# A change to a kernel

A Trainium2 kernel in Tile. Each change is traced through the code before it is run; then its result is given, and at the end why.

## The reference

~~~python
import numpy as np
import jax
import jax.numpy as jnp
def _softmax(x, axis=-1):
    return jax.nn.softmax(x, axis=axis)
def _gelu(x):
    return jax.nn.gelu(x, approximate=True)
def _silu(x):
    return jax.nn.silu(x)
def _sigmoid(x):
    return jax.nn.sigmoid(x)
def _layernorm(x, axis=-1, eps=1e-05):
    m = jnp.mean(x, axis=axis, keepdims=True)
    v = jnp.var(x, axis=axis, keepdims=True)
    return (x - m) / jnp.sqrt(v + eps)
def _scatter_add(tgt, idx, src, axis=0):
    return tgt.at[idx].add(src)
def _segment_sum(src, seg, n):
    return jax.ops.segment_sum(src, seg, n)
kernel_name = 'mk_macaron_d1_jaxref_r8_2f255a'
def setup_inputs(seed: int=0):
    np.random.seed(seed)
    _w = jnp.asarray
    def _L0_attn_setup():
        import jax, jax.numpy as jnp
        import numpy as np
        D_INNER = 256
        D_STATE = 16
        key = jax.random.key(seed)
        k1, k2 = jax.random.split(key)
        B, L = (4, 256)
        x = jax.random.normal(k1, (B, L, D_INNER), dtype=jnp.float32)
        A_init = jnp.arange(1, D_STATE + 1, dtype=jnp.float32)
        A_log = jnp.log(jnp.broadcast_to(A_init[None, :], (D_INNER, D_STATE)))
        D = jnp.ones((D_INNER,), dtype=jnp.float32)
        fan_in = D_INNER
        bound = 1.0 / np.sqrt(fan_in)
        W_xproj = jax.random.uniform(k2, (D_INNER + 2 * D_STATE, D_INNER), minval=-bound, maxval=bound, dtype=jnp.float32)
        return {'x': x, 'A_log': A_log, 'D': D, 'W_xproj': W_xproj}
    _L0_attn_in = _L0_attn_setup()
    def _L0_ffn_setup():
        import jax, jax.numpy as jnp
        import numpy as np
        E, TOPK, H, I, NSH = (8, 2, 256, 640, 2)
        B, S = (2, 128)
        key = jax.random.key(seed)
        ks = jax.random.split(key, 8)
        sc = 0.02
        return {'x': jax.random.normal(ks[0], (B, S, H), dtype=jnp.float32), 'w_router': jax.random.normal(ks[1], (E, H), dtype=jnp.float32), 'wg': jax.random.normal(ks[2], (E, I, H), dtype=jnp.float32) * sc, 'wu': jax.random.normal(ks[3], (E, I, H), dtype=jnp.float32) * sc, 'wd': jax.random.normal(ks[4], (E, H, I), dtype=jnp.float32) * sc, 'sg': jax.random.normal(ks[5], (NSH, I, H), dtype=jnp.float32) * sc, 'su': jax.random.normal(ks[6], (NSH, I, H), dtype=jnp.float32) * sc, 'sd': jax.random.normal(ks[7], (NSH, H, I), dtype=jnp.float32) * sc}
    _L0_ffn_in = _L0_ffn_setup()
    _d = {'L0_attn_x': _L0_attn_in['x'], 'L0_attn_A_log': _L0_attn_in['A_log'], 'L0_attn_D': _L0_attn_in['D'], 'L0_attn_W_xproj': _L0_attn_in['W_xproj'], 'L0_ffn_w_router': _L0_ffn_in['w_router'], 'L0_ffn_wg': _L0_ffn_in['wg'], 'L0_ffn_wu': _L0_ffn_in['wu'], 'L0_ffn_wd': _L0_ffn_in['wd'], 'L0_ffn_sg': _L0_ffn_in['sg'], 'L0_ffn_su': _L0_ffn_in['su'], 'L0_ffn_sd': _L0_ffn_in['sd']}
    _x0 = _d['L0_attn_x']
    _d['L0_attn_x'] = jax.random.normal(jax.random.fold_in(jax.random.key(seed), 1), (4, 256, 256), dtype=_x0.dtype)
    del _x0
    return _d
def reference(L0_attn_x, L0_attn_A_log, L0_attn_D, L0_attn_W_xproj, L0_ffn_w_router, L0_ffn_wg, L0_ffn_wu, L0_ffn_wd, L0_ffn_sg, L0_ffn_su, L0_ffn_sd):
    def _L0_attn_ref(x, A_log, D, W_xproj):
        import jax, jax.numpy as jnp
        import numpy as np
        D_INNER = 256
        D_STATE = 16
        Bsz, L, Dm = x.shape
        N = A_log.shape[1]
        x_proj = jnp.einsum('bld,ed->ble', x, W_xproj)
        dt = jax.nn.softplus(x_proj[..., :Dm])
        B_ssm = x_proj[..., Dm:Dm + N]
        C_ssm = x_proj[..., Dm + N:]
        A = -jnp.exp(A_log)
        def step(h, inp):
            x_t, dt_t, B_t, C_t = inp
            A_bar = jnp.exp(dt_t[..., None] * A)
            B_bar = dt_t[..., None] * B_t[:, None, :]
            h = A_bar * h + B_bar * x_t[..., None]
            y_t = jnp.einsum('bdn,bn->bd', h, C_t) + D * x_t
            return (h, y_t)
        xs = (jnp.swapaxes(x, 0, 1), jnp.swapaxes(dt, 0, 1), jnp.swapaxes(B_ssm, 0, 1), jnp.swapaxes(C_ssm, 0, 1))
        h0 = jnp.zeros((Bsz, Dm, N), dtype=x.dtype)
        _, ys = jax.lax.scan(step, h0, xs)
        return jnp.swapaxes(ys, 0, 1)
    def _L0_ffn_ref(x, w_router, wg, wu, wd, sg, su, sd):
        import jax, jax.numpy as jnp
        import numpy as np
        E, TOPK, H, I, NSH = (8, 2, 256, 640, 2)
        B, S = (2, 128)
        b, s, h = x.shape
        xt = x.reshape(-1, h)
        T = xt.shape[0]
        logits = jnp.einsum('th,eh->te', xt.astype(jnp.float32), w_router.astype(jnp.float32))
        scores = jax.nn.sigmoid(logits)
        topk_w, topk_i = jax.lax.top_k(scores, TOPK)
        topk_w = topk_w / jnp.sum(topk_w, axis=-1, keepdims=True)
        comb = jnp.zeros((T, E), dtype=xt.dtype)
        comb = comb.at[jnp.arange(T)[:, None], topk_i].add(topk_w.astype(xt.dtype))
        gate = jax.nn.silu(jnp.einsum('th,eih->tei', xt, wg))
        up = jnp.einsum('th,eih->tei', xt, wu)
        expert_out = jnp.einsum('tei,ehi->teh', gate * up, wd)
        out = jnp.einsum('te,teh->th', comb, expert_out)
        sgate = jax.nn.silu(jnp.einsum('th,jih->tji', xt, sg))
        sup = jnp.einsum('th,jih->tji', xt, su)
        out = out + jnp.einsum('tji,jhi->th', sgate * sup, sd)
        return out.reshape(b, s, h)
    x = L0_attn_x
    x = x + 0.5 * _L0_ffn_ref(_layernorm(x, axis=-1), L0_ffn_w_router, L0_ffn_wg, L0_ffn_wu, L0_ffn_wd, L0_ffn_sg, L0_ffn_su, L0_ffn_sd)
    x = x + _L0_attn_ref(_layernorm(x, axis=-1), L0_attn_A_log, L0_attn_D, L0_attn_W_xproj)
    x = x + 0.5 * _L0_ffn_ref(_layernorm(x, axis=-1), L0_ffn_w_router, L0_ffn_wg, L0_ffn_wu, L0_ffn_wd, L0_ffn_sg, L0_ffn_su, L0_ffn_sd)
    return x
_drawn_inputs = setup_inputs
def setup_inputs(seed=0):
    import zlib
    import numpy as np
    out = dict(_drawn_inputs(seed))
    spreads = {'L0_attn_D': (1.0, 0.2)}
    factors = {'L0_ffn_w_router': 4.585, 'L0_ffn_wg': 3.966, 'L0_ffn_wu': 3.882, 'L0_ffn_wd': 3.939}
    for name, (base, spread) in spreads.items():
        noise = np.random.default_rng([zlib.crc32(name.encode()), seed]).standard_normal(out[name].shape)
        drawn = base * np.exp(spread * noise) if base else spread * noise
        out[name] = jnp.asarray(drawn.astype(out[name].dtype))
    for name, factor in factors.items():
        out[name] = (out[name] * factor).astype(out[name].dtype)
    return out
~~~

## The kernel

This version passes the check below. Parts that the changes do not touch are left out, as marked.

~~~python
from contextlib import ExitStack, contextmanager
import concourse.bass as bass
import concourse.tile as tile
from concourse import mybir
from concourse.masks import make_identity
from concourse._compat import with_exitstack
F32 = mybir.dt.float32
F16 = mybir.dt.float16
I32 = mybir.dt.int32
AF = mybir.ActivationFunctionType
ALU = mybir.AluOpType
AX = mybir.AxisListType
PSUM = bass.MemoryType.PSUM
DRAM = bass.MemoryType.DRAM
P = 128
T = 1024
H = 256
E = 8
NSH = 2
I = 640
NI = I // P
G2 = 2 * I
NB = 4
NT = T // P
NS = 16
NMORE = (2 * T) // P - 1
NBLK = E + NMORE
ROW = 2 * H
SX = 2.0 ** 11
SW = 2.0 ** 8
SH = 2.0 ** 4
SGU = 1.0 / (SX * SW)
SHU = SH * SGU
SY = 0.5 / (SH * SW)
LMIN = -87.25
DPRE = 5
PLO = ()
LNACT = ()
BIG = 1.5 * P * 2.0 ** 23
S1N = 3
FIRST = (11, 4)
WIN = (40, 17, 17)
AHEAD = 4
FRONT = 2
LAG = 2
RGU = 5
YB = 1
MIX = (10, 10)
DS = 3, (3, 4)
DW = 1, (2, 2)
SB = (2, 3, 1, 1)
HB = 3
BB = 3
NAB = 2
NUSUAL = 12
ALIAS = {"kv": "r_gt", "hotb": "r_eq", "bs": "r_pr", "mp": "r_gt", "nbk": "r_gt"}
CHUNKS = ((0, 256), (512, 256), (1024, 128))
PASSES = ((0, 0), (0, 1), (1, 0))
def _drain(g):
    for _ in g:
        pass
def _interleave(*gens):
    live = [[g, n, 0] for g, n in gens]
    while live:
        best = min(live, key=lambda s: s[2] / s[1])
        try:
            next(best[0])
            best[2] += 1
        except StopIteration:
            live.remove(best)
@with_exitstack
def kernel_body(ctx: ExitStack, tc: tile.TileContext, x, wgu, wd, wr, wx, alog, dvec, out):
    nc = tc.nc
    pool = lambda name, bufs, **kw: ctx.enter_context(tc.tile_pool(name=name, bufs=bufs, **kw))
# ... lines 75 to 77 left out
    sm = pool("small", 2)
    dp = pool("dram", 1, space=DRAM)
    w_s = wp.tile([P, NSH, 3, 2, G2], F16, name="w_s")
    w_r = wp.tile([P, E, 3, 2, G2], F16, name="w_r")
    xa = cp.tile([P, NT, H], F32, name="xa")
    x_t = x.rearrange("b (t p) h -> p (b t) h", p=P)
    out_r = out.rearrange("b l h -> (b l) h")
    def region(i):
        return w_s[:, i] if i < NSH else w_r[:, i - NSH]
    LAST = NSH + E - 1
    def load_expert(i, last):
        e = E + i if i < NSH else i - NSH
        srcs = wgu[e, :, 0], wgu[e, :, 1], wd[e].rearrange("p c h -> p (c h)")
        view = lambda j, n: region(j)[:, n].rearrange("p a c -> p (a c)").bitcast(F32)
        raws = [view(i + 1, n) for n in range(3)] if i < LAST else [view(i, 1), view(i, 2), last]
        for n in range(3) if i < LAST else (2, 0, 1):
            nc.sync.dma_start(raws[n], srcs[n])
            yield
        raws_of[i] = raws
    raws_of = {}
    def split_expert(i):
        for n, raw in enumerate(raws_of[i]):
            hi, lo = region(i)[:, n, 0], region(i)[:, n, 1]
            if (i, n) in PLO:
                nc.scalar.activation(raw, raw, AF.Copy, scale=SW)
# ... lines 103 to 111 left out
    wr_sb = cp.tile([P, 2, E], F32, name="wr_sb")
# ... lines 113 to 116 left out
    a_neg = cp.tile([P, 2, NS], F32, name="a_neg")
    nc.sync.dma_start(a_neg, alog)
    id32 = cp.tile([P, P], F32, name="id32")
    make_identity(nc, id32)
    id16 = cp.tile([P, P], F16, name="id16")
    nc.vector.tensor_copy(id16, id32)
    mhalf = cp.tile([P, 2], F32, name="mhalf")
    nc.vector.memset(mhalf, -0.5)
    ones16 = cp.tile([P, P], F16, name="ones16")
    nc.vector.memset(ones16, 1.0)
    tri16 = cp.tile([P, P], F16, name="tri16")
# ... lines 128 to 130 left out
    low = cp.tile([P, E, E], F16, name="low")
# ... lines 132 to 134 left out
    def iota(shape, pattern, base, mult, name):
        t = cp.tile(shape, F32, name=name)
        nc.gpsimd.iota(t, pattern, base=base, channel_multiplier=mult, allow_small_or_imprecise_dtypes=True)
        return t
# ... lines 139 to 142 left out
    row = cp.tile([P, P], F16, name="row")
    nc.gpsimd.iota(row, [[-1, P]], base=0, channel_multiplier=0, allow_small_or_imprecise_dtypes=True)
    chain = cp.tile([P, E * NT], F16, name="chain")
    nc.vector.memset(chain, 1.0)
    nc.vector.memset(chain.rearrange("p (e t) -> p e t", t=NT)[:, :, 0:1], 0.0)
    ones8 = cp.tile([P, E], F32, name="ones8")
    nc.vector.memset(ones8, 1.0)
    vals = cp.tile([P, 2, NT, E], F32, name="vals")
    xs = [dp.tile([T, ROW], F16, name=f"xs{f}") for f in range(2)]
    acc = [dp.tile([T + P, H], F32, name=f"acc{f}") for f in range(2)]
    bc_d = [dp.tile([2 * NS, 256], F32, name=f"bc_d{b}") for b in range(NB)]
    def layernorm(b, tg, scale=1.0):
        xn = sm.tile([P, 2, H], F32, tag="xn", name=f"xn_{tg}{b}", bufs=1)
        st = sm.tile([P, 2, 6], F32, tag="lnst", name=f"lnst_{tg}{b}")
        mv = sm.tile([P, 2, 2], F32, tag="lnmv", name=f"lnmv_{tg}{b}")
        rs = sm.tile([P, 2], F32, tag="lnrs", name=f"lnrs_{tg}{b}")
# ... lines 159 to 163 left out
        if tg in LNACT:
            nb = sm.tile([P, 2], F32, tag="lnnb", name=f"lnnb_{tg}{b}")
# ... lines 166 to 174 left out
    def transpose32(bank, xn, tg, b):
        pt = bank(f"pt32_{tg}{b}")
        for k in range(2):
            for i in range(2):
                nc.tensor.transpose(pt[:, k * 256 + i * P:k * 256 + (i + 1) * P],
                                    xn[:, i, k * P:(k + 1) * P], id32)
        xnT = sm.tile([P, 2, 256], F32, tag="xnT", name=f"xnT_{tg}{b}")
        nc.scalar.activation(xnT.rearrange("p k l -> p (k l)"), pt, AF.Copy)
        return xnT
    def split_tokens(rows, xn):
        for i in range(2):
            nc.scalar.activation(rows[:, i, 0:H], xn[:, i], AF.Copy)
            nc.gpsimd.tensor_tensor(rows[:, i, H:2 * H], xn[:, i], rows[:, i, 0:H], ALU.subtract)
    def shared_xT(bank, rows, tg, b):
        pt = bank(f"pt16_{tg}{b}", F16, 1024)
        for hl in range(2):
            for k in range(2):
                for i in range(2):
                    o = (hl * 2 + k) * 256 + i * P
                    c = hl * H + k * P
                    nc.tensor.transpose(pt[:, o:o + P], rows[:, i, c:c + P], id16)
        xT = xtp.tile([P, 2, 2, 256], F16, tag="xT", name=f"xT_{tg}{b}")
        nc.scalar.activation(xT.rearrange("p a k l -> p (a k l)"), pt, AF.Copy)
        return xT
    def logits(lg, o, xnT):
        for i in range(2):
            for k in range(2):
                nc.tensor.matmul(lg[:, o + i * E:o + (i + 1) * E], xnT[:, k, i * P:(i + 1) * P], wr_sb[:, k],
                                 start=k == 0, stop=k == 1)
    def routing(rp, f):
        new = lambda shape, s, dt: rp.tile(shape, dt, tag=f"q_{s}", name=f"{s}{f}", bufs=1)
        q = {"cum": new([P, NT, E] if f else [P, E * NT], "cum", F16), "sel": new([P, 2, NT, E], "sel", F16),
             "kk": new([P, 2, NT], "kk", F32), "val": new([P, 2, NT, 3], "val", F16),
             "nrf": new([P, 2, NT], "nrf", F16), "first": new([P, 2, NT], "first", F16)}
        if f:
            nc.vector.memset(q["cum"][:, NT - 1], 0.0)
            q["last"] = q["cum"][:, NT - 1]
        else:
            q["last"] = q["cum"].rearrange("p (e t) -> p e t", t=NT)[:, :, NT - 1]
            q["head"] = q["cum"].rearrange("p (e t) -> p e t", t=NT)[:, :, 1]
        nc.vector.tensor_copy(q["val"][:, :, :, 0], tok1)
        return q
    def route(rp, bank, lg, q, f, t0, nt):
        nm = lambda s: f"{s}_{f}_{t0}"
        tmp = lambda shape, s, dt=F32: rp.tile(shape, dt, tag=f"r_{s}", name=nm(s), bufs=1)
        N = nt * E
# ... lines 221 to 224 left out
        nc.scalar.activation(ex, ex, AF.Exp, scale=-1.0 / SX)
# ... lines 226 to 288 left out
    def finalize(rp, bank, q, f):
        nm = lambda s: f"{s}_{f}"
        new = lambda shape, s, dt=F32: sm.tile(shape, dt, tag=f"z_{s}", name=nm(s), bufs=1)
        tmp = lambda shape, s, dt=F32: rp.tile(shape, dt, tag=ALIAS.get(s, f"z_{s}"), name=nm(s), bufs=1)
# ... lines 293 to 295 left out
            nc.tensor.matmul(cnt[:, E:2 * E], ones16, q["head"], start=True, stop=True)
        hots = []
        for a in range(2):
            hot = rp.tile([P, NT, P], F16, tag="hh", name=nm(f"hot{a}"), bufs=HB)
# ... lines 300 to 310 left out
        nb = tmp([P, E], "nb")
        nc.vector.tensor_reduce(nb, nbk, AX.X, ALU.add)
        end = tmp([P, E], "end")
        nc.vector.tensor_tensor_scan(end, ones8, nb, 0.0, ALU.mult, ALU.add)
        nc.vector.tensor_tensor(nb, end, nb, ALU.subtract)
        bs = tmp([P, 2 * NT, E], "bs")
        nc.vector.tensor_tensor(bs, q["sel"].rearrange("p a t e -> p (a t) e"),
                                nb[:, None].to_broadcast([P, 2 * NT, E]), ALU.mult)
        bk = tmp([P, 2 * NT], "bk")
        nc.vector.tensor_reduce(bk, bs, AX.X, ALU.add)
        nc.vector.scalar_tensor_tensor(bk, bk, float(P), q["kk"].rearrange("p a t -> p (a t)"), ALU.mult, ALU.add)
        full = [P, 2 * NT, NMORE]
        nc.vector.tensor_tensor(hot[:, :, E:], bk.unsqueeze(2).to_broadcast(full),
                                jblk[:, None].to_broadcast(full), ALU.is_equal)
        full = [P, 2 * NT, 3, NBLK]
        kv = tmp(full, "kv", F16)
        nc.vector.tensor_tensor(kv, hot[:, :, None].to_broadcast(full),
                                q["val"].rearrange("p a t c -> p (a t) c").unsqueeze(3).to_broadcast(full),
                                ALU.mult)
        pm = bank(nm("pm"))
        for i in range(2 * NT):
            nc.tensor.matmul(pm[:, :3 * NBLK], hots[i // NT][:, i % NT],
                             kv[:, i].rearrange("p c j -> p (c j)"), start=i == 0, stop=i == 2 * NT - 1)
        le = tmp([1, NMORE, E], "le")
        full = [1, NMORE, E]
        nc.vector.scalar_tensor_tensor(le, end[0:1, None, :].to_broadcast(full), float(P),
                                       jblk[0:1, :, None].to_broadcast(full), ALU.mult, ALU.is_lt)
        bef = tmp([1, NMORE], "bef")
        nc.vector.tensor_reduce(bef, le, AX.X, ALU.add)
        be = new([1, NMORE], "be", I32)
        nc.vector.tensor_scalar(be, bef, float(E - 1), None, ALU.min)
        mp = tmp([P, 3, NBLK], "mp")
        nc.vector.tensor_copy(mp.rearrange("p c j -> p (c j)"), pm[:, :3 * NBLK])
        src = new([P, NBLK], "src", I32)
        nc.vector.tensor_scalar(src, mp[:, 0], -1.0, 0.0, ALU.add, ALU.max)
        wt = new([P, NBLK], "wt")
        nc.vector.tensor_tensor(wt, mp[:, 1], mp[:, 2], ALU.add)
        nc.vector.tensor_scalar(wt, wt, SY / SX, None, ALU.mult)
        pad = tmp([P, NBLK], "pad")
        nc.vector.tensor_scalar(pad, mp[:, 0], 0.5, dump, ALU.is_lt, ALU.mult)
        dst = new([P, NBLK], "dst", I32)
        nc.vector.tensor_tensor(dst, pad, src, ALU.add)
        used = new([1, 1], "used", I32)
        if f == 0:
            over = tmp([1, 1], "over")
            nc.vector.tensor_reduce(over, cnt[0:1, E:2 * E], AX.X, ALU.max)
            nc.vector.tensor_scalar(over, over, P + 0.5, float(2 * NBLK), ALU.is_gt, ALU.mult)
            nc.vector.tensor_tensor(used, over, end[0:1, E - 1:E], ALU.add)
        else:
            nc.vector.tensor_copy(used, end[0:1, E - 1:E])
        return be, src, dst, wt, used
    def expert(e):
        return e if isinstance(e, int) else bass.ds(e, 1)
    def block_load(rp, bank, plan, f, j):
        xb = rp.tile([P, ROW], F16, tag="xb", name=f"xb_{f}{j}", bufs=4)
        nc.gpsimd.indirect_dma_start(xb, None, xs[f][:, :], bass.IndirectOffsetOnAxis(plan[1][:, j:j + 1], 0))
        return xb
    def block_front(rp, plan, f, j, xb):
        xbT = rp.tile([P, 4, P], F16, tag="xbT", name=f"xbT_{f}{j}", bufs=3)
        nc.sync.dma_start_transpose(xbT, xb)
        return xbT
    def block_up(rp, bank, f, j, ev, xbT, hs, c):
        c0, w = CHUNKS[c]
        gu = bank("gu", f"gu_{f}{j}{c}")
        n = 0
        for k in range(2):
            for xi, wi in PASSES:
                nc.tensor.matmul(gu[:, :2 * w], xbT[:, xi * 2 + k],
                                 w_r[:, expert(ev), k, wi, c0:c0 + 2 * w],
                                 start=n == 0, stop=n == 5)
                n += 1
        sg = rp.tile([P, 256], F32, tag="sg", name=f"sg_{f}{j}{c}")
        nc.scalar.activation(sg[:, :w], gu[:, :w], AF.Silu, scale=SGU)
        nc.vector.scalar_tensor_tensor(sg[:, :w], gu[:, w:2 * w], SHU, sg[:, :w], ALU.mult, ALU.mult)
        hi, lo = (hs[:, q * I + c0 // 2:q * I + c0 // 2 + w] for q in range(2))
        nc.scalar.activation(hi, sg[:, :w], AF.Copy)
        nc.vector.tensor_tensor(lo, sg[:, :w], hi, ALU.subtract)
    def block_turn(rp, f, j, hs):
        hT = rp.tile([P, 2 * NI, P], F16, tag="hT", name=f"hT_{f}{j}", bufs=3)
        nc.sync.dma_start_transpose(hT, hs)
        return hT
    def block_down(rp, bank, plan, f, j, ev, hT):
        py = bank("y", f"py_{f}{j}")
        for c in range(NI):
            nc.tensor.matmul(py, hT[:, c], w_r[:, expert(ev), 2, :, c * H:(c + 1) * H],
                             start=c == 0, stop=False)
            nc.tensor.matmul(py[:, :H], hT[:, NI + c], w_r[:, expert(ev), 2, 0, c * H:(c + 1) * H],
                             start=False, stop=c == NI - 1)
        yo = rp.tile([P, H], F32, tag="yo", name=f"yo_{f}{j}")
        nc.scalar.activation(yo, py[:, :H], AF.Copy, scale=plan[3][:, j:j + 1])
        nc.vector.scalar_tensor_tensor(yo, py[:, H:], plan[3][:, j:j + 1], yo, ALU.mult, ALU.add)
        nc.gpsimd.indirect_dma_start(acc[f][:, :], bass.IndirectOffsetOnAxis(plan[2][:, j:j + 1], 0), yo, None,
                                     compute_op=ALU.add)
    def preload(plan, f):
        x2 = sm.tile([P, FRONT, ROW], F16, tag="xn", name=f"xb_{f}", bufs=1)
        t2 = sm.tile([P, FRONT, 4, P], F16, tag="xnT", name=f"xbT_{f}")
        for j in range(FRONT):
            nc.gpsimd.indirect_dma_start(x2[:, j], None, xs[f][:, :],
                                         bass.IndirectOffsetOnAxis(plan[1][:, j:j + 1], 0))
            nc.sync.dma_start_transpose(t2[:, j], x2[:, j])
        return {j: t2[:, j] for j in range(FRONT)}
    def run_blocks(rp, bank, plan, f, j0, j1, pre):
        xb = {j: block_load(rp, bank, plan, f, j) for j in range(j0 + len(pre), min(j0 + AHEAD, j1))}
        xbT = dict(pre) or {j: block_front(rp, plan, f, j, xb.pop(j)) for j in range(j0, min(j0 + FRONT, j1))}
        ev, hT = {}, {}
        for j in range(j0, j1 + LAG):
            if j < j1:
                ev[j] = j
                if j >= E:
                    ev[j] = nc.tensor.value_load(plan[0][0:1, j - E:j - E + 1], min_val=0, max_val=E - 1)
                hs = rp.tile([P, 2 * I], F16, tag="hs", name=f"hs_{f}{j}")
                for c in range(3):
                    block_up(rp, bank, f, j, ev[j], xbT[j], hs, c)
                hT[j] = block_turn(rp, f, j, hs)
            if j + FRONT < j1:
                xbT[j + FRONT] = block_front(rp, plan, f, j + FRONT, xb.pop(j + FRONT))
            if j + AHEAD < j1:
                xb[j + AHEAD] = block_load(rp, bank, plan, f, j + AHEAD)
            if j - LAG >= j0:
                block_down(rp, bank, plan, f, j - LAG, ev.pop(j - LAG), hT.pop(j - LAG))
            yield
    @contextmanager
    def block_pools(name, gu, y):
        with tc.tile_pool(name=f"rps{name}", bufs=1, space=PSUM) as rps, \
                tc.tile_pool(name=f"routed{name}", bufs=2) as rp:
            nbuf = {"gu": gu, "y": y}
            yield rp, lambda tag, name, dt=F32, w=512: rps.tile([P, w], dt, tag=tag, name=name, bufs=nbuf[tag])
    def rare(plan, f):
        used = nc.values_load(plan[4][0:1, 0:1], min_val=NMORE + 1 - E, max_val=NMORE + 2 * NBLK)
        with tc.If(used > NUSUAL):
            with block_pools(f"_{f}", 6, 2) as (rp, bank):
                _drain(run_blocks(rp, bank, plan, f, E, NBLK, {}))
            nc.vector.tensor_copy(plan[2][:, E:], dump.to_broadcast([P, NMORE]))
    def shared_ffn(sh, gub, yb, xT, f, b, tanh, depth, bufs):
        def up(s, c):
            gu = gub(f"sgu_{f}{b}{s}{c}")
            blk = min(c // 2, 2)
            w = CHUNKS[blk][1]
            go = CHUNKS[blk][0] + (c - 2 * blk) * P
            for q, o in enumerate((go, go + w)):
                n = 0
                for k in range(2):
                    for xi, wi in PASSES:
                        nc.tensor.matmul(gu[:, q * 256:(q + 1) * 256], w_s[:, s, k, wi, o:o + P],
                                         xT[:, xi, k], start=n == 0, stop=n == 5)
                        n += 1
            th = sh.tile([P, 256], F32, tag="sth", name=f"sth_{f}{b}{s}{c}", bufs=bufs[0])
            if tanh:
                nc.scalar.activation(th, gu[:, :256], AF.Tanh, scale=0.5 * SGU)
                nc.vector.scalar_tensor_tensor(th, th, 1.0, gu[:, :256], ALU.add, ALU.mult)
                nc.vector.scalar_tensor_tensor(th, th, 0.5 * SGU * SHU, gu[:, 256:], ALU.mult, ALU.mult)
            else:
                nc.scalar.activation(th, gu[:, :256], AF.Silu, scale=SGU)
                nc.vector.scalar_tensor_tensor(th, gu[:, 256:], SHU, th, ALU.mult, ALU.mult)
            hT = sh.tile([P, 2, 256], F16, tag="shT", name=f"shT_{f}{b}{s}{c}", bufs=bufs[1])
            nc.scalar.activation(hT[:, 0], th, AF.Copy)
            nc.gpsimd.tensor_tensor(hT[:, 1], th, hT[:, 0], ALU.subtract)
            return hT
        py = yb(f"spy_{f}{b}")
        def down(s, c, hT):
            for i in range(2):
                for n, (hi, wi) in enumerate(PASSES):
                    nc.tensor.matmul(py[:, i * H:(i + 1) * H], hT[:, hi, i * P:(i + 1) * P],
                                     w_s[:, s, 2, wi, c * H:(c + 1) * H],
                                     start=s == 0 and c == 0 and i == 0 and n == 0,
                                     stop=s == NSH - 1 and c == NI - 1 and n == 2, skip_group_check=True)
        pend = []
        for s in range(NSH):
            for c in range(NI):
                pend.append((s, c, up(s, c)))
                if len(pend) > depth:
                    down(*pend.pop(0))
# ... lines 483 to 485 left out
        xv = xa[:, 2 * b:2 * b + 2].rearrange("p t h -> p (t h)")
        nc.vector.scalar_tensor_tensor(xv, py, SY, xv, ALU.mult, ALU.add)
        yield
    def ssm_pre(ap, bank, dtxb, b):
        xn = layernorm(b, "s")
        xnT = transpose32(bank, xn, "s", b)
        yield
        pb = bank(f"pb_{b}")
        for k in range(2):
            nc.tensor.matmul(pb[:2 * NS, :256], wx_sb[:, k, H:], xnT[:, k], start=k == 0, stop=k == 1)
        bc = ap.tile([2 * NS, 256], F32, tag="bc", name=f"bc_{b}", bufs=1)
        nc.vector.tensor_copy(bc, pb[:2 * NS, :256])
        nc.sync.dma_start(bc_d[b], bc)
        yield
        pd = bank(f"pd_{b}")
        for m in range(2):
            for k in range(2):
                nc.tensor.matmul(pd[:, m * 256:(m + 1) * 256], wx_sb[:, k, m * P:(m + 1) * P], xnT[:, k],
                                 start=k == 0, stop=k == 1)
        dt = ap.tile([P, 2, 256], F32, tag="dt", name=f"dt_{b}")
        dtf = dt.rearrange("p m l -> p (m l)")
        nc.scalar.activation(dtf, pd, AF.Abs)
        nc.scalar.activation(dtf, dtf, AF.Exp, scale=-1.0)
        nc.scalar.activation(dtf, dtf, AF.Ln, bias=1.0)
        nc.vector.scalar_tensor_tensor(dtf, pd, 0.0, dtf, ALU.max, ALU.add)
        yield
        dtx = dtxb(f"dtx_{b}")
        nc.vector.tensor_tensor(dtx, dtf, xnT.rearrange("p m l -> p (m l)"), ALU.mult)
        return dt, dtx, xnT
    def ssm_slices(ap, abb, py, b, dt, dtx, xnT):
        def head(n):
            bb = ap.tile([P, 256], F32, tag="bb", name=f"bb_{b}{n}", bufs=BB)
            cb = ap.tile([P, 256], F32, tag="cb", name=f"cb_{b}{n}", bufs=BB)
            nc.sync.dma_start(bb, bc_d[b][n:n + 1].to_broadcast([P, 256]))
            nc.sync.dma_start(cb, bc_d[b][NS + n:NS + n + 1].to_broadcast([P, 256]))
            ab = abb[n % len(abb)]
            for m in range(2):
                nc.scalar.activation(ab[:, m * 256 + 1:(m + 1) * 256], dt[:, m, 1:], AF.Exp,
                                     scale=a_neg[:, m, n:n + 1])
            hh = ap.tile([P, 2, 256], F32, tag="hh", name=f"hh_{b}{n}", bufs=HB)
            nc.vector.tensor_tensor(hh, dtx.rearrange("p (m l) -> p m l", m=2),
                                    bb[:, None].to_broadcast([P, 2, 256]), ALU.mult)
            return hh, cb, ab
        for m in range(2):
            nc.scalar.activation(xnT[:, m], xnT[:, m], AF.Copy, scale=d_sb[:, m:m + 1])
        nc.tensor.matmul(py, id32, xnT.rearrange("p m l -> p (m l)"), start=True, stop=False)
        nxt = head(0)
        for n in range(NS):
            hh, cb, ab = nxt
            if n + 1 < NS:
                nxt = head(n + 1)
            hf = hh.rearrange("p m l -> p (m l)")
            nc.vector.tensor_tensor_scan(hf, ab, hf, 0.0, ALU.mult, ALU.add)
            nc.gpsimd.tensor_tensor(hh, hh, cb[:, None].to_broadcast([P, 2, 256]), ALU.mult)
            nc.tensor.matmul(py, id32, hf, start=False, stop=n == NS - 1)
            yield
    def ssm_post(op, bank, py, b):
        yT = op.tile([P, 2, 256], F32, tag="io", name=f"yT_{b}", bufs=1)
        nc.scalar.activation(yT.rearrange("p m l -> p (m l)"), py, AF.Copy)
        pt = bank(f"pty_{b}")
        for i in range(2):
            for m in range(2):
                nc.tensor.transpose(pt[:, i * 256 + m * P:i * 256 + (m + 1) * P],
                                    yT[:, m, i * P:(i + 1) * P], id32)
        xv = xa[:, 2 * b:2 * b + 2].rearrange("p t h -> p (t h)")
        nc.vector.tensor_tensor(xv, pt, xv, ALU.add)
    xT1 = {}
    with tc.tile_pool(name="aps", bufs=1, space=PSUM) as aps, tc.tile_pool(name="stage", bufs=1) as stp:
        mk = lambda tag, bufs: (lambda name, dt=F32, w=512: aps.tile([P, w], dt, tag=tag, name=name, bufs=bufs))
        bank, gub, yb, rbank = mk("t", SB[0]), mk("gu", SB[1]), mk("y", SB[2]), mk("r", SB[3])
        lg = mk("lg", 1)("lg_0")
        rows = stp.tile([P, NT, ROW], F16, name="rows0")
        q0 = routing(stp, 0)
        plans = []
        pres = []
        zero = stp.tile([P, P], F32, name="zero")
        nc.gpsimd.memset(zero, 0.0)
        xn = layernorm(0, "f0", SX)
        split_tokens(rows[:, 0:2], xn)
        nc.sync.dma_start(xs[0][0:2 * P].rearrange("(t p) c -> p t c", p=P), rows[:, 0:2])
        xT1[0] = shared_xT(bank, rows[:, 0:2], "f0", 0)
        for i in range(LAST):
            _drain(load_expert(i, None))
        last = load_expert(LAST, stp.tile([P, G2], F32, name="raw"))
        next(last)
        wx_sb = cp.tile([P, 2, H + 2 * NS], F32, name="wx_sb")
        d_sb = cp.tile([P, 2], F32, name="d_sb")
        def dispatch0():
            logits(lg, 0, transpose32(bank, xn, "f0", 0))
            yield
            for b in range(1, NB):
                xb = layernorm(b, "f0", SX)
                split_tokens(rows[:, 2 * b:2 * b + 2], xb)
                nc.sync.dma_start(xs[0][2 * b * P:(2 * b + 2) * P].rearrange("(t p) c -> p t c", p=P),
                                  rows[:, 2 * b:2 * b + 2])
                logits(lg, 2 * b * E, transpose32(bank, xb, "f0", b))
                yield
            route(stp, rbank, lg, q0, 0, 0, NT)
            nc.scalar.activation(a_neg, a_neg, AF.Exp)
            nc.gpsimd.tensor_scalar(a_neg, a_neg, -1.0, 1.0, ALU.mult, ALU.mult)
            yield
            plans.append(finalize(stp, rbank, q0, 0))
            pres.append(preload(plans[0], 0))
            yield
        def s1():
            for b in range(S1N):
                if b:
                    xT1[b] = shared_xT(bank, rows[:, 2 * b:2 * b + 2], "f0", b)
                yield from shared_ffn(stp, gub, yb, xT1[b], 0, b, False, *DS)
            for b in range(S1N, NB):
                xT1[b] = shared_xT(bank, rows[:, 2 * b:2 * b + 2], "f0", b)
            yield
        def splits():
            for i in range(LAST):
                for n, _ in enumerate(split_expert(i)):
                    if i == LAST - 1 and n:
                        next(last, None)
                    yield
            _drain(last)
            nc.sync.dma_start(acc[0].rearrange("(p j) (g h) -> p (j g) h", p=P, g=2),
                              zero[:, None, :].to_broadcast([P, 2 * NT + 2, P]))
            yield from split_expert(LAST)
            nc.sync.dma_start(wx_sb, wx)
            nc.sync.dma_start(d_sb, dvec)
            nc.sync.dma_start(acc[1][T:T + P].rearrange("p (g h) -> p g h", g=2),
                              zero[:, None, :].to_broadcast([P, 2, P]))
        d0 = dispatch0()
        for _ in range(DPRE):
            next(d0)
        sp = splits()
        for _ in range(3):
            next(sp)
        _interleave((s1(), S1N * 11), (d0, 1000), (sp, 30))
    rare(plans[0], 0)
    mid = ExitStack()
    ops = mid.enter_context(tc.tile_pool(name="ops", bufs=1, space=PSUM))
    op = mid.enter_context(tc.tile_pool(name="op", bufs=2))
    pbank = lambda name, dt=F32, w=512: ops.tile([P, w], dt, tag="p", name=name)
    dtxb = lambda name, dt=F32, w=512: ops.tile([P, w], dt, tag="dtx", name=name)
    state = {}
    def combine(b):
        ra = op.tile([P, 2, H], F32, tag="io", name=f"ra_{b}", bufs=1)
        nc.sync.dma_start(ra, acc[0][2 * b * P:(2 * b + 2) * P].rearrange("(t p) h -> p t h", p=P))
        xv = xa[:, 2 * b:2 * b + 2]
        nc.vector.tensor_tensor(xv, ra, xv, ALU.add)
    def pre(b):
        combine(b)
        yield
        state[b] = yield from ssm_pre(op, pbank, dtxb, b)
    with block_pools("0", RGU, YB) as (rp, bank):
        blocks = run_blocks(rp, bank, plans[0], 0, 0, E + NUSUAL, pres[0])
        for _ in range(E + LAG):
            next(blocks)
        p0 = pre(0)
        _interleave((blocks, MIX[0]), (p0, MIX[1]))
    with tc.tile_pool(name="cps", bufs=1, space=PSUM) as cps, tc.tile_pool(name="ssm", bufs=2) as ap:
        mk = lambda tag, bufs: (lambda name, dt=F32, w=512: cps.tile([P, w], dt, tag=tag, name=name, bufs=bufs))
        bank, gub, yb, pyb, rbank = mk("t", 1), mk("gu", 2), mk("y", 1), mk("py", 1), mk("r", 1)
        abb = [ap.tile([P, 512], F32, name=f"ab{i}", bufs=1) for i in range(NAB)]
        for ab in abb:
            nc.vector.memset(ab.rearrange("p (m l) -> p m l", m=2)[:, :, 0:1], 0.0)
        q1 = routing(ap, 1)
        def slices(b):
            py = pyb(f"ppy_{b}")
            yield from ssm_slices(ap, abb, py, b, *state[b])
            ssm_post(op, bank, py, b)
            yield
        def prep(b):
            xn = layernorm(b, "f1", SX)
            xnT = transpose32(bank, xn, "f1", b)
            rows = ap.tile([P, 2, ROW], F16, tag="rows", name=f"rows1_{b}", bufs=1)
            lg = rbank(f"lg_1{b}")
            logits(lg, 0, xnT)
            split_tokens(rows, xn)
            yield
            xT1[b] = shared_xT(bank, rows, "f1", b)
            yield
            nc.sync.dma_start(xs[1][2 * b * P:(2 * b + 2) * P].rearrange("(t p) c -> p t c", p=P), rows)
            route(ap, bank, lg, q1, 1, 2 * b, 2)
            if b == NB - 1:
                plans.append(finalize(ap, bank, q1, 1))
                pres.append(preload(plans[1], 1))
            yield
        def s2(b):
            if b < 0:
                yield from shared_ffn(ap, gub, yb, xT1[NB + b], 0, NB + b, True, *DW)
            else:
                yield from prep(b)
                yield from shared_ffn(ap, gub, yb, xT1[b], 1, b, True, *DW)
                nc.sync.dma_start(acc[1][2 * b * P:(2 * b + 2) * P].rearrange("(t p) h -> p t h", p=P),
                                    xa[:, 2 * b:2 * b + 2])
                yield
        early = [s2(b) for b in range(S1N - NB, -1)]
        def ahead():
            for g in early:
                yield from g
        _drain(ahead())
        for b in range(NB):
            def chain(b=b):
                yield from slices(b)
            gens = [(chain(), WIN[1]), (s2(b - 1), WIN[2])]
            if b + 1 < NB:
                gens.insert(0, (pre(b + 1), WIN[0]))
            _interleave(*gens)
        _drain(s2(NB - 1))
    mid.close()
    rare(plans[1], 1)
    with block_pools("1", 6, 2) as (rp, bank):
        _drain(run_blocks(rp, bank, plans[1], 1, 0, E + NUSUAL, pres[1]))
    nc.sync.dma_start(out_r.rearrange("(p r) h -> p (r h)", p=P), acc[1][0:T].rearrange("(p r) h -> p (r h)", p=P))
def _layout(inputs):
    import numpy as np
    g = {k[3:]: np.asarray(v) for k, v in inputs.items()}
    wg = np.concatenate([g["ffn_wg"], g["ffn_sg"]]).transpose(0, 2, 1)
# ... lines 700 to 704 left out
    wd = np.concatenate([g["ffn_wd"], g["ffn_sd"]]).transpose(0, 2, 1)
    wd = wd.reshape(E + NSH, NI, P, H).transpose(0, 2, 1, 3)
    halves = lambda a: a.reshape((2, P) + a.shape[1:]).swapaxes(0, 1)
    arrays = {
# ... lines 709 to 715 left out
    }
    return {k: np.ascontiguousarray(v) for k, v in arrays.items()}
def build(arrays):
    import concourse.bacc as bacc
    nc = bacc.Bacc("TRN2", target_bir_lowering=False, num_devices=1)
    args = [nc.dram_tensor(k, a.shape, mybir.dt.from_np(a.dtype), kind="ExternalInput").ap()
            for k, a in arrays.items()]
    args.append(nc.dram_tensor("out", (NB, 256, H), F32, kind="ExternalOutput").ap())
    with tile.TileContext(nc, schedule_with_timeline_sim=True) as tc:
        kernel_body(tc, *args)
    return nc
def kernel(**inputs):
    from concourse.bass_utils import run_bass_kernel_spmd
    arrays = _layout(inputs)
    nc = build(arrays)
    r = run_bass_kernel_spmd(nc, [arrays], core_ids=[0])
    return r.results[0]["out"]
~~~

## The check

Each version is built for the chip and then run in the instruction-level simulator with its race detector on. The run must end, and the outputs must be finite and agree with the reference within bounds. A version can fail by a data race, a semaphore race, a deadlock, NaN or inf, wrong values, a read of memory that it has not written, or a refusal by the build. The simulator fills memory that was never written with NaN and refuses most reads of bytes that still belong to an earlier tile. Tile gives a tile its slot at its first write; tiles of one tag take their slots in the order in which the code first writes them, while other ready work may be reordered; a deadlock over slots is found when the kernel is built.

## Change 1, to the kernel above

~~~diff
--- before.py
+++ after.py
@@ -43,9 +43,12 @@
 AHEAD = 4
 FRONT = 2
 LAG = 2
-RGU = 5
-YB = 1
+BUFS = ((2, 2, 2, 2, 1), (4, 3, 2, 3, 2))
+G0 = (4, 1)
+SS0 = (2, 1, 1, 1)
 MIX = (10, 10)
+SKIP = 0
+LOP = (2,)
 DS = 3, (3, 4)
 DW = 1, (2, 2)
 SB = (2, 3, 1, 1)
@@ -359,17 +362,25 @@
         else:
             nc.vector.tensor_copy(used, end[0:1, E - 1:E])
         return be, src, dst, wt, used
+    def gated(th, gate, up, tanh):
+        if tanh:
+            nc.scalar.activation(th, gate, AF.Tanh, scale=0.5 * SGU)
+            nc.vector.scalar_tensor_tensor(th, th, 1.0, gate, ALU.add, ALU.mult)
+            nc.vector.scalar_tensor_tensor(th, th, 0.5 * SGU * SHU, up, ALU.mult, ALU.mult)
+        else:
+            nc.scalar.activation(th, gate, AF.Silu, scale=SGU)
+            nc.vector.scalar_tensor_tensor(th, up, SHU, th, ALU.mult, ALU.mult)
     def expert(e):
         return e if isinstance(e, int) else bass.ds(e, 1)
     def block_load(rp, bank, plan, f, j):
-        xb = rp.tile([P, ROW], F16, tag="xb", name=f"xb_{f}{j}", bufs=4)
+        xb = rp.tile([P, ROW], F16, tag="xb", name=f"xb_{f}{j}", bufs=BUFS[f][0])
         nc.gpsimd.indirect_dma_start(xb, None, xs[f][:, :], bass.IndirectOffsetOnAxis(plan[1][:, j:j + 1], 0))
         return xb
     def block_front(rp, plan, f, j, xb):
-        xbT = rp.tile([P, 4, P], F16, tag="xbT", name=f"xbT_{f}{j}", bufs=3)
+        xbT = rp.tile([P, 4, P], F16, tag="xbT", name=f"xbT_{f}{j}", bufs=BUFS[f][1])
         nc.sync.dma_start_transpose(xbT, xb)
         return xbT
-    def block_up(rp, bank, f, j, ev, xbT, hs, c):
+    def block_up(rp, bank, f, j, ev, xbT, hs, c, tanh):
         c0, w = CHUNKS[c]
         gu = bank("gu", f"gu_{f}{j}{c}")
         n = 0
@@ -380,13 +391,12 @@
                                  start=n == 0, stop=n == 5)
                 n += 1
         sg = rp.tile([P, 256], F32, tag="sg", name=f"sg_{f}{j}{c}")
-        nc.scalar.activation(sg[:, :w], gu[:, :w], AF.Silu, scale=SGU)
-        nc.vector.scalar_tensor_tensor(sg[:, :w], gu[:, w:2 * w], SHU, sg[:, :w], ALU.mult, ALU.mult)
+        gated(sg[:, :w], gu[:, :w], gu[:, w:2 * w], tanh)
         hi, lo = (hs[:, q * I + c0 // 2:q * I + c0 // 2 + w] for q in range(2))
         nc.scalar.activation(hi, sg[:, :w], AF.Copy)
-        nc.vector.tensor_tensor(lo, sg[:, :w], hi, ALU.subtract)
+        (nc.gpsimd if tanh and c in LOP else nc.vector).tensor_tensor(lo, sg[:, :w], hi, ALU.subtract)
     def block_turn(rp, f, j, hs):
-        hT = rp.tile([P, 2 * NI, P], F16, tag="hT", name=f"hT_{f}{j}", bufs=3)
+        hT = rp.tile([P, 2 * NI, P], F16, tag="hT", name=f"hT_{f}{j}", bufs=BUFS[f][3])
         nc.sync.dma_start_transpose(hT, hs)
         return hT
     def block_down(rp, bank, plan, f, j, ev, hT):
@@ -396,7 +406,7 @@
                              start=c == 0, stop=False)
             nc.tensor.matmul(py[:, :H], hT[:, NI + c], w_r[:, expert(ev), 2, 0, c * H:(c + 1) * H],
                              start=False, stop=c == NI - 1)
-        yo = rp.tile([P, H], F32, tag="yo", name=f"yo_{f}{j}")
+        yo = rp.tile([P, H], F32, tag="yo", name=f"yo_{f}{j}", bufs=BUFS[f][4])
         nc.scalar.activation(yo, py[:, :H], AF.Copy, scale=plan[3][:, j:j + 1])
         nc.vector.scalar_tensor_tensor(yo, py[:, H:], plan[3][:, j:j + 1], yo, ALU.mult, ALU.add)
         nc.gpsimd.indirect_dma_start(acc[f][:, :], bass.IndirectOffsetOnAxis(plan[2][:, j:j + 1], 0), yo, None,
@@ -409,7 +419,7 @@
                                          bass.IndirectOffsetOnAxis(plan[1][:, j:j + 1], 0))
             nc.sync.dma_start_transpose(t2[:, j], x2[:, j])
         return {j: t2[:, j] for j in range(FRONT)}
-    def run_blocks(rp, bank, plan, f, j0, j1, pre):
+    def run_blocks(rp, bank, plan, f, j0, j1, pre, tanh=NBLK):
         xb = {j: block_load(rp, bank, plan, f, j) for j in range(j0 + len(pre), min(j0 + AHEAD, j1))}
         xbT = dict(pre) or {j: block_front(rp, plan, f, j, xb.pop(j)) for j in range(j0, min(j0 + FRONT, j1))}
         ev, hT = {}, {}
@@ -418,9 +428,9 @@
                 ev[j] = j
                 if j >= E:
                     ev[j] = nc.tensor.value_load(plan[0][0:1, j - E:j - E + 1], min_val=0, max_val=E - 1)
-                hs = rp.tile([P, 2 * I], F16, tag="hs", name=f"hs_{f}{j}")
+                hs = rp.tile([P, 2 * I], F16, tag="hs", name=f"hs_{f}{j}", bufs=BUFS[f][2])
                 for c in range(3):
-                    block_up(rp, bank, f, j, ev[j], xbT[j], hs, c)
+                    block_up(rp, bank, f, j, ev[j], xbT[j], hs, c, j >= tanh)
                 hT[j] = block_turn(rp, f, j, hs)
             if j + FRONT < j1:
                 xbT[j + FRONT] = block_front(rp, plan, f, j + FRONT, xb.pop(j + FRONT))
@@ -455,13 +465,7 @@
                                          xT[:, xi, k], start=n == 0, stop=n == 5)
                         n += 1
             th = sh.tile([P, 256], F32, tag="sth", name=f"sth_{f}{b}{s}{c}", bufs=bufs[0])
-            if tanh:
-                nc.scalar.activation(th, gu[:, :256], AF.Tanh, scale=0.5 * SGU)
-                nc.vector.scalar_tensor_tensor(th, th, 1.0, gu[:, :256], ALU.add, ALU.mult)
-                nc.vector.scalar_tensor_tensor(th, th, 0.5 * SGU * SHU, gu[:, 256:], ALU.mult, ALU.mult)
-            else:
-                nc.scalar.activation(th, gu[:, :256], AF.Silu, scale=SGU)
-                nc.vector.scalar_tensor_tensor(th, gu[:, 256:], SHU, th, ALU.mult, ALU.mult)
+            gated(th, gu[:, :256], gu[:, 256:], tanh)
             hT = sh.tile([P, 2, 256], F16, tag="shT", name=f"shT_{f}{b}{s}{c}", bufs=bufs[1])
             nc.scalar.activation(hT[:, 0], th, AF.Copy)
             nc.gpsimd.tensor_tensor(hT[:, 1], th, hT[:, 0], ALU.subtract)
@@ -512,33 +516,37 @@
         dtx = dtxb(f"dtx_{b}")
         nc.vector.tensor_tensor(dtx, dtf, xnT.rearrange("p m l -> p (m l)"), ALU.mult)
         return dt, dtx, xnT
-    def ssm_slices(ap, abb, py, b, dt, dtx, xnT):
+    def ssm_slices(ap, abb, py, b, dt, dtx, xnT, bufs=(HB, BB, BB), ahead=True):
         def head(n):
-            bb = ap.tile([P, 256], F32, tag="bb", name=f"bb_{b}{n}", bufs=BB)
-            cb = ap.tile([P, 256], F32, tag="cb", name=f"cb_{b}{n}", bufs=BB)
+            bb = ap.tile([P, 256], F32, tag="bb", name=f"bb_{b}{n}", bufs=bufs[1])
+            cb = ap.tile([P, 256], F32, tag="cb", name=f"cb_{b}{n}", bufs=bufs[2])
             nc.sync.dma_start(bb, bc_d[b][n:n + 1].to_broadcast([P, 256]))
             nc.sync.dma_start(cb, bc_d[b][NS + n:NS + n + 1].to_broadcast([P, 256]))
             ab = abb[n % len(abb)]
             for m in range(2):
                 nc.scalar.activation(ab[:, m * 256 + 1:(m + 1) * 256], dt[:, m, 1:], AF.Exp,
                                      scale=a_neg[:, m, n:n + 1])
-            hh = ap.tile([P, 2, 256], F32, tag="hh", name=f"hh_{b}{n}", bufs=HB)
+            hh = ap.tile([P, 2, 256], F32, tag="hh", name=f"hh_{b}{n}", bufs=bufs[0])
             nc.vector.tensor_tensor(hh, dtx.rearrange("p (m l) -> p m l", m=2),
                                     bb[:, None].to_broadcast([P, 2, 256]), ALU.mult)
             return hh, cb, ab
         for m in range(2):
             nc.scalar.activation(xnT[:, m], xnT[:, m], AF.Copy, scale=d_sb[:, m:m + 1])
         nc.tensor.matmul(py, id32, xnT.rearrange("p m l -> p (m l)"), start=True, stop=False)
-        nxt = head(0)
+        nxt = None
         for n in range(NS):
-            hh, cb, ab = nxt
-            if n + 1 < NS:
-                nxt = head(n + 1)
+            hh, cb, ab = nxt or head(n)
+            nxt = head(n + 1) if ahead and n + 1 < NS else None
             hf = hh.rearrange("p m l -> p (m l)")
             nc.vector.tensor_tensor_scan(hf, ab, hf, 0.0, ALU.mult, ALU.add)
             nc.gpsimd.tensor_tensor(hh, hh, cb[:, None].to_broadcast([P, 2, 256]), ALU.mult)
             nc.tensor.matmul(py, id32, hf, start=False, stop=n == NS - 1)
             yield
+    def scan_coefs(ap, n):
+        abb = [ap.tile([P, 512], F32, name=f"ab{i}", bufs=1) for i in range(n)]
+        for ab in abb:
+            nc.vector.memset(ab.rearrange("p (m l) -> p m l", m=2)[:, :, 0:1], 0.0)
+        return abb
     def ssm_post(op, bank, py, b):
         yT = op.tile([P, 2, 256], F32, tag="io", name=f"yT_{b}", bufs=1)
         nc.scalar.activation(yT.rearrange("p m l -> p (m l)"), py, AF.Copy)
@@ -632,18 +640,23 @@
         combine(b)
         yield
         state[b] = yield from ssm_pre(op, pbank, dtxb, b)
-    with block_pools("0", RGU, YB) as (rp, bank):
-        blocks = run_blocks(rp, bank, plans[0], 0, 0, E + NUSUAL, pres[0])
+    with block_pools("0", *G0) as (rp, bank), tc.tile_pool(name="ssm0", bufs=1) as ap, \
+            tc.tile_pool(name="ssm0p", bufs=1, space=PSUM) as aps:
+        blocks = run_blocks(rp, bank, plans[0], 0, 0, E + NUSUAL, pres[0], E + LAG + SKIP)
         for _ in range(E + LAG):
             next(blocks)
-        p0 = pre(0)
-        _interleave((blocks, MIX[0]), (p0, MIX[1]))
+        abb = scan_coefs(ap, SS0[3])
+        def ssm0():
+            yield from pre(0)
+            py = aps.tile([P, 512], F32, name="ppy_0")
+            yield from ssm_slices(ap, abb, py, 0, *state[0], bufs=SS0[:3], ahead=False)
+            ssm_post(op, pbank, py, 0)
+            yield
+        _interleave((ssm0(), MIX[1]), (blocks, MIX[0]))
     with tc.tile_pool(name="cps", bufs=1, space=PSUM) as cps, tc.tile_pool(name="ssm", bufs=2) as ap:
         mk = lambda tag, bufs: (lambda name, dt=F32, w=512: cps.tile([P, w], dt, tag=tag, name=name, bufs=bufs))
         bank, gub, yb, pyb, rbank = mk("t", 1), mk("gu", 2), mk("y", 1), mk("py", 1), mk("r", 1)
-        abb = [ap.tile([P, 512], F32, name=f"ab{i}", bufs=1) for i in range(NAB)]
-        for ab in abb:
-            nc.vector.memset(ab.rearrange("p (m l) -> p m l", m=2)[:, :, 0:1], 0.0)
+        abb = scan_coefs(ap, NAB)
         q1 = routing(ap, 1)
         def slices(b):
             py = pyb(f"ppy_{b}")
@@ -675,15 +688,13 @@
                 nc.sync.dma_start(acc[1][2 * b * P:(2 * b + 2) * P].rearrange("(t p) h -> p t h", p=P),
                                     xa[:, 2 * b:2 * b + 2])
                 yield
-        early = [s2(b) for b in range(S1N - NB, -1)]
+        early = [s2(b) for b in range(S1N - NB, 0)]
         def ahead():
             for g in early:
                 yield from g
-        _drain(ahead())
-        for b in range(NB):
-            def chain(b=b):
-                yield from slices(b)
-            gens = [(chain(), WIN[1]), (s2(b - 1), WIN[2])]
+        _interleave((ahead(), FIRST[0]), (pre(1), FIRST[1]))
+        for b in range(1, NB):
+            gens = [(slices(b), WIN[1]), (s2(b - 1), WIN[2])]
             if b + 1 < NB:
                 gens.insert(0, (pre(b + 1), WIN[0]))
             _interleave(*gens)
~~~

### Trace

1. The diff, hunk by hunk.
- Constants: `BUFS`, `G0 = (4, 1)`, `SS0 = (2, 1, 1, 1)`, `SKIP`, `LOP` replace `RGU`, `YB`. `FIRST = (11, 4)` was already defined.
- `gated`: the tanh and Silu gate code, now shared by `block_up` and `shared_ffn`.
- Routed tags: for f=0 `xb` goes from 4 to 2, `xbT` 3 to 2, `hT` 3 to 2, `yo` 2 to 1; f=1 keeps the old counts.
- `block_up`: tanh for `j >= tanh`; with tanh and c=2 the low half goes to `nc.gpsimd`.
- `ssm_slices`: buffer counts and `ahead` become arguments; `scan_coefs` holds the allocation and memset of `ab`.
- Middle phase: pools `ssm0` and `ssm0p`; `ssm0()` runs pre, slices and post of batch 0, listed before the blocks.
- Last phase: `early` becomes `range(S1N - NB, 0)`, `pre(1)` runs beside it, and the loop starts at b=1.

2. PSUM in the middle phase. `ops` holds `p` and `dtx`, one bank each. `G0` gives gu 4 and y 1, and `ssm0p` gives 1: 2+5+1 = 8 banks. The last phase is 1+2+1+1+1 plus 2, again 8. The Trainium skill gives 8 banks of 2 KiB, and every tile here is 2 KiB a partition. It fits.

3. SBUF in the middle phase. `routed0` is now xb 2048, xbT 2048, sg 2048, hs 5120, hT 5120, yo 1024 = 17408 bytes; it was 24064. `ssm0` is hh 4096, bb 1024, cb 1024, ab 2048 = 8192. The sum is 25600, a growth of 1536. Is that too much beside `op`? The last phase also keeps `op` open, and its `ssm` pool holds hh 6144, bb 3072, cb 3072, ab 4096, rows 2048, sth 2048, shT 2048 = 22528, then 608 of `q_` tiles, 2208 for `kv` and 512 for `bs`: 25856, with more uncounted. That phase is unchanged in size and larger, so the middle phase fits where it did.

4. `xb` with 2 slots, main run. `pres[0]` covers 0 and 1, so the first loads are j=2 and 3. At j=0 `block_front` reads xb2 before `block_load` of xb4; at j=10 it reads xb12 before xb14 is loaded. Never more than two are live in code order.

5. `xb` in `rare(plans[0], 0)`. There `pre` is empty, so loads 8, 9, 10, 11 come before the first `block_front`. Does xb10 wait for ever? It needs xb8 released, by a `dma_start_transpose` on sync. That transpose needs only xb8 and a free `xbT` slot, and it does not depend on xb10. Ready work may pass a tile waiting for a slot, so the transpose of 8 issues, then load 10; the same for 9 and 11. No cycle.

6. `hT` with 2 slots and `LAG = 2`. At j=2 `block_turn(2)` is written before `block_down(0)`, with hT0 and hT1 live. So hT2 waits for down 0. Down 0 needs hT0 (done), a `y` bank and its own `yo`; none of these depends on hT2, and the `up` matmuls of block 2 do not either. A middle trip, j=11: hT11 waits for down 9, which needs py from down 8, freed by the two reads into `yo`, and `yo` itself freed by the scatter of block 8. All point backwards. At j=20 and 21 only downs remain. The chain is acyclic, with less overlap.

7. `xbT` with 2 slots: at step j, `block_front(j+2)` follows every read of `xbT[j]`, so j+1 and j+2 are live. `yo` with one slot waits on the scatter only.

8. Does `combine(0)` now read `acc[0]` too early? Ten `next(blocks)` run j=0..9, so downs 0..7 are written. Formerly the tie in `_interleave` let block step 10 (down 8) go first; now `ssm0` goes first. Blocks 9..19 were already scattered after that read. Blocks 0..7 are each expert's first block (`ev[j] = j`). In `finalize`, `over` compares the counts from `q["head"]`, the running count at tile 1, with `P + 0.5`; a larger count adds `2 * NBLK` to `used`, so `rare` does blocks 8 and up first and sends their `dst` to `dump`. Thus batch 0 needs no block from 8 on. The rank order is in left-out lines of `route` and `finalize`; the printed test treats block 8 like 9. The later scatters and this read touch one tile, which Tile orders.

9. The tanh form. With z = SGU*gate, th = tanh(z/2), then (th+1)*gate, then times 0.5*SGU*SHU*up: SHU*up*z*(1+tanh(z/2))/2, which is SHU*up*silu(z). Each `scalar_tensor_tensor` has one PSUM input, `gate` or `up`, within the Trainium skill's limit of one for VectorE. The `gpsimd` subtract has `lo`, `sg`, `hi` all in SBUF, so no PSUM reaches GpSimd. It writes columns 512..639 and 1152..1279 is its actual `lo` range: with q=1 and c0//2=512, the start is 640+512 = 1152, width 128, end 1280. The first range is `hi`. Correct width.

10. `ssm_slices` with `ahead=False`. n=0: `nxt` is None, so `head(0)`; n=7 and n=15 likewise, each allocating bb, cb, hh after the previous reads are written. The single `ab` is overwritten by Exp at columns 1..255 and 257..511 after the scan that reads it; columns 0 and 256 keep the zeros of `scan_coefs`. With `ahead=True`, n=0 takes head 0 then head 1, as formerly.

11. Who writes what batch 0 reads? `state[0]` is set by `yield from pre(0)` before `*state[0]` is evaluated. `wx_sb` and `d_sb` are loaded in `splits`, in the first phase. `py` starts with `start=True` over all 512 columns. `ssm_post` takes `pbank`, whose earlier tile `pd_0` is last read for `dt`; `io` passes from `ra_0` to `yT_0`. Both precede in code.

12. Last phase. `range(-1, 0)` gives s2(-1), the shared FFN of batch 3, before `pre(3)` at b=2. `pre(1)` completes before `slices(1)` reads `state[1]`. b=1,2,3 run s2(0), s2(1), s2(2); then s2(3). `xa` of batch 0 is finished before `prep(0)`. The rebinding of `ap`, `aps` is harmless: the earlier generators are drained.

13. Weighing. No fault is found. The riskiest new access is the read of `acc[0]` in `combine(0)` before block 8, closed by the `over` test into `used`; next is `hT` with two slots, closed because `block_down(j - 2)` never depends on hT(j). A pass is expected, the remaining doubt lying in the scheduler's handling of those slots.

Verdict before the run: it passes the check (chance of passing: 87 in 100).

### Result

The version passed the check.

## Why change 1 passed

A near version gave wrong values:

~~~text
output 0 (4, 256, 256): relative error 3.555e-02 (under 2e-2 is asked for); farthest at (0, 44, 43): 5.687687873840332 for 9.492781639099121
~~~

From that version to this one:

~~~diff
--- before.py
+++ after.py
@@ -517,5 +517,5 @@
         nc.vector.tensor_tensor(dtx, dtf, xnT.rearrange("p m l -> p (m l)"), ALU.mult)
         return dt, dtx, xnT
-    def ssm_slices(ap, abb, py, b, dt, dtx, xnT, bufs=(HB, BB, BB)):
+    def ssm_slices(ap, abb, py, b, dt, dtx, xnT, bufs=(HB, BB, BB), ahead=True):
         def head(n):
             bb = ap.tile([P, 256], F32, tag="bb", name=f"bb_{b}{n}", bufs=bufs[1])
@@ -534,9 +534,8 @@
             nc.scalar.activation(xnT[:, m], xnT[:, m], AF.Copy, scale=d_sb[:, m:m + 1])
         nc.tensor.matmul(py, id32, xnT.rearrange("p m l -> p (m l)"), start=True, stop=False)
-        nxt = head(0)
+        nxt = None
         for n in range(NS):
-            hh, cb, ab = nxt
-            if n + 1 < NS:
-                nxt = head(n + 1)
+            hh, cb, ab = nxt or head(n)
+            nxt = head(n + 1) if ahead and n + 1 < NS else None
             hf = hh.rearrange("p m l -> p (m l)")
             nc.vector.tensor_tensor_scan(hf, ab, hf, 0.0, ALU.mult, ALU.add)
@@ -651,5 +650,5 @@
             yield from pre(0)
             py = aps.tile([P, 512], F32, name="ppy_0")
-            yield from ssm_slices(ap, abb, py, 0, *state[0], bufs=SS0[:3])
+            yield from ssm_slices(ap, abb, py, 0, *state[0], bufs=SS0[:3], ahead=False)
             ssm_post(op, pbank, py, 0)
             yield
~~~

`SS0[3]` is 1, so in the middle phase `ab = abb[n % len(abb)]` names the same tile for every n. The place that could most easily break is the order of the Exp that fills it and the scan that reads it. With `ahead=False`, `nxt` is always None, so `nxt or head(n)` writes the decay factors of state n, and `tensor_tensor_scan(hf, ab, hf, ...)` reads them before `head(n + 1)` is written.

The near version always called `nxt = head(n + 1)` before scan n. Both Exps then came first in code order, and Tile keeps conflicting accesses to one tile in the order written. Scans 0 to 14 therefore used the factors of state n + 1; only scan 15 had its own. Nothing was unordered or unwritten, so the run ended with finite numbers: error 3.555e-02, farthest at (0, 44, 43), inside batch 0, the only batch scanned there.

The last phase still looks ahead. `scan_coefs(ap, NAB)` with NAB = 2 protects it, as the inline list of `NAB` tiles did in the kernel above: `head(n + 1)` fills the other tile. `hh`, `bb` and `cb` are fresh tiles on each call, with 2, 1 and 1 slots in the middle phase; too few slots can delay such tiles or deadlock the build, but cannot give one state the values of another. The deciding rule comes from the code: program order on one shared tile.

On a chip. No chip run of this version is shown, and a pass in the simulator leaves that open.

The trace in hindsight. The forecast was right. Step 10 decided it: "The single `ab` is overwritten by Exp at columns 1..255 and 257..511 after the scan that reads it" is exactly the order that the near version lacked. Step 13, however, ranks the `acc[0]` read and `hT` as riskiest and omits `ab`. No step's conclusion is found false; in step 9 the words "It writes columns 512..639" are a slip, since the subtract only reads that `hi` range and writes 1152..1279, and the step corrects this itself. The pass settles, for the simulator, the slot doubts of steps 5 and 6, the SBUF fit of step 3 and the earlier `combine(0)` of step 8 on the test's inputs. The ranking behind step 8 rested partly on left-out lines of `route` and `finalize`; an input that triggers `rare` was not shown to run.

To carry over. When a loop that prepares step n + 1 before using step n is given fewer hand-rotated buffers, check that the tile indexed by `n % len(abb)` is not rewritten before its reader in code order; Tile will faithfully keep the wrong order.
